# Start-up rework: order of the first loads, early layer-norm on the Vector engine, and the Tensor engine's filler matmuls before the first scores

A Trainium2 kernel in raw Bass, reviewed for correctness before it was run.

## The reference

~~~python
import numpy as np
import jax
import jax.numpy as jnp
def _softmax(x, axis=-1):
    return jax.nn.softmax(x, axis=axis)
def _gelu(x):
    return jax.nn.gelu(x, approximate=True)
def _silu(x):
    return jax.nn.silu(x)
def _sigmoid(x):
    return jax.nn.sigmoid(x)
def _layernorm(x, axis=-1, eps=1e-05):
    m = jnp.mean(x, axis=axis, keepdims=True)
    v = jnp.var(x, axis=axis, keepdims=True)
    return (x - m) / jnp.sqrt(v + eps)
def _scatter_add(tgt, idx, src, axis=0):
    return tgt.at[idx].add(src)
def _segment_sum(src, seg, n):
    return jax.ops.segment_sum(src, seg, n)
kernel_name = 'mk_hybrid_d1_jaxref_r8_9f1d19'
def setup_inputs(seed: int=0):
    np.random.seed(seed)
    _w = jnp.asarray
    def _L0_attn_a_setup():
        import jax, jax.numpy as jnp
        import numpy as np
        HIDDEN = 256
        HEADS = 16
        HEAD_DIM = HIDDEN // HEADS
        key = jax.random.key(seed)
        ks = jax.random.split(key, 9)
        B, S = (1, 512)
        scale = 1.0 / np.sqrt(HIDDEN)
        x = jax.random.normal(ks[0], (B, S, HIDDEN), dtype=jnp.float32)
        Wq = jax.random.normal(ks[1], (HIDDEN, HIDDEN), dtype=jnp.float32) * scale
        Wk = jax.random.normal(ks[2], (HIDDEN, HIDDEN), dtype=jnp.float32) * scale
        Wv = jax.random.normal(ks[3], (HIDDEN, HIDDEN), dtype=jnp.float32) * scale
        Wo = jax.random.normal(ks[4], (HIDDEN, HIDDEN), dtype=jnp.float32) * scale
        bq = jax.random.normal(ks[5], (HIDDEN,), dtype=jnp.float32) * 0.01
        bk = jax.random.normal(ks[6], (HIDDEN,), dtype=jnp.float32) * 0.01
        bv = jax.random.normal(ks[7], (HIDDEN,), dtype=jnp.float32) * 0.01
        bo = jax.random.normal(ks[8], (HIDDEN,), dtype=jnp.float32) * 0.01
        return {'x': x, 'Wq': Wq, 'bq': bq, 'Wk': Wk, 'bk': bk, 'Wv': Wv, 'bv': bv, 'Wo': Wo, 'bo': bo}
    _L0_attn_a_in = _L0_attn_a_setup()
    def _L0_attn_b_setup():
        import jax, jax.numpy as jnp
        import numpy as np
        DECAY = 0.95
        def smear(x, decay):
            a = jnp.full_like(x, decay)
            def combine(c1, c2):
                a1, b1 = c1
                a2, b2 = c2
                return (a1 * a2, a2 * b1 + b2)
            _, y = jax.lax.associative_scan(combine, (a, x), axis=1)
            return y
        key = jax.random.key(seed)
        ks = jax.random.split(key, 5)
        B, S, E, M = (4, 512, 256, 256)
        x = jax.random.normal(ks[0], (B, S, E), dtype=jnp.float32)
        s = 0.02
        Wv = jax.random.normal(ks[1], (E, M), dtype=jnp.float32) * s
        Wg = jax.random.normal(ks[2], (E, M), dtype=jnp.float32) * s
        bg = jnp.zeros((M,), dtype=jnp.float32)
        Wq = jax.random.normal(ks[3], (E, M), dtype=jnp.float32) * s
        bq = jnp.zeros((M,), dtype=jnp.float32)
        Wo = jax.random.normal(ks[4], (M, E), dtype=jnp.float32) * s
        return {'x': x, 'Wv': Wv, 'Wg': Wg, 'bg': bg, 'Wq': Wq, 'bq': bq, 'Wo': Wo}
    _L0_attn_b_in = _L0_attn_b_setup()
    def _L0_ffn_setup():
        import jax, jax.numpy as jnp
        import numpy as np
        B, S, D, H = (4, 256, 256, 1024)
        def fwht(x):
            orig_shape = x.shape
            n = orig_shape[-1]
            x = x.reshape(-1, n)
            h = 1
            while h < n:
                xb = x.reshape(-1, n // (2 * h), 2, h)
                a = xb[:, :, 0, :]
                b = xb[:, :, 1, :]
                x = jnp.stack([a + b, a - b], axis=2).reshape(-1, n)
                h *= 2
            scale = jnp.asarray(1.0 / np.sqrt(n), dtype=x.dtype)
            return (x * scale).reshape(orig_shape)
        key = jax.random.key(seed)
        kx, k1, k2, k3 = jax.random.split(key, 4)
        x = jax.random.normal(kx, (B, S, D), dtype=jnp.float32)
        W1 = jax.random.normal(k1, (H, D), dtype=jnp.float32) * (1.0 / np.sqrt(D))
        W2 = jax.random.normal(k2, (D, H), dtype=jnp.float32) * (1.0 / np.sqrt(H))
        W3 = jax.random.normal(k3, (H, D), dtype=jnp.float32) * (1.0 / np.sqrt(D))
        return {'x': x, 'W1': W1, 'W2': W2, 'W3': W3}
    _L0_ffn_in = _L0_ffn_setup()
    _d = {'L0_attn_a_x': _L0_attn_a_in['x'], 'L0_attn_a_Wq': _L0_attn_a_in['Wq'], 'L0_attn_a_bq': _L0_attn_a_in['bq'], 'L0_attn_a_Wk': _L0_attn_a_in['Wk'], 'L0_attn_a_bk': _L0_attn_a_in['bk'], 'L0_attn_a_Wv': _L0_attn_a_in['Wv'], 'L0_attn_a_bv': _L0_attn_a_in['bv'], 'L0_attn_a_Wo': _L0_attn_a_in['Wo'], 'L0_attn_a_bo': _L0_attn_a_in['bo'], 'L0_attn_b_Wv': _L0_attn_b_in['Wv'], 'L0_attn_b_Wg': _L0_attn_b_in['Wg'], 'L0_attn_b_bg': _L0_attn_b_in['bg'], 'L0_attn_b_Wq': _L0_attn_b_in['Wq'], 'L0_attn_b_bq': _L0_attn_b_in['bq'], 'L0_attn_b_Wo': _L0_attn_b_in['Wo'], 'L0_ffn_W1': _L0_ffn_in['W1'], 'L0_ffn_W2': _L0_ffn_in['W2'], 'L0_ffn_W3': _L0_ffn_in['W3']}
    _x0 = _d['L0_attn_a_x']
    _d['L0_attn_a_x'] = jax.random.normal(jax.random.fold_in(jax.random.key(seed), 1), (4, 512, 256), dtype=_x0.dtype)
    del _x0
    return _d
def reference(L0_attn_a_x, L0_attn_a_Wq, L0_attn_a_bq, L0_attn_a_Wk, L0_attn_a_bk, L0_attn_a_Wv, L0_attn_a_bv, L0_attn_a_Wo, L0_attn_a_bo, L0_attn_b_Wv, L0_attn_b_Wg, L0_attn_b_bg, L0_attn_b_Wq, L0_attn_b_bq, L0_attn_b_Wo, L0_ffn_W1, L0_ffn_W2, L0_ffn_W3):
    def _L0_attn_a_ref(x, Wq, bq, Wk, bk, Wv, bv, Wo, bo):
        import jax, jax.numpy as jnp
        import numpy as np
        HIDDEN = 256
        HEADS = 16
        HEAD_DIM = HIDDEN // HEADS
        B, S, D = x.shape
        H, Hd = (HEADS, HEAD_DIM)
        Q = (x @ Wq.T + bq).reshape(B, S, H, Hd).transpose(0, 2, 1, 3)
        K = (x @ Wk.T + bk).reshape(B, S, H, Hd).transpose(0, 2, 1, 3)
        V = (x @ Wv.T + bv).reshape(B, S, H, Hd).transpose(0, 2, 1, 3)
        scores = jnp.einsum('bhqd,bhkd->bhqk', Q, K) / jnp.sqrt(jnp.float32(Hd))
        attn = jax.nn.softmax(scores, axis=-1)
        out = jnp.einsum('bhqk,bhkd->bhqd', attn, V)
        out = out.transpose(0, 2, 1, 3).reshape(B, S, D)
        return out @ Wo.T + bo
    def _L0_attn_b_ref(x, Wv, Wg, bg, Wq, bq, Wo):
        import jax, jax.numpy as jnp
        import numpy as np
        DECAY = 0.95
        def smear(x, decay):
            a = jnp.full_like(x, decay)
            def combine(c1, c2):
                a1, b1 = c1
                a2, b2 = c2
                return (a1 * a2, a2 * b1 + b2)
            _, y = jax.lax.associative_scan(combine, (a, x), axis=1)
            return y
        scale = jnp.float32(np.sqrt(1.0 - DECAY))
        gate = jax.nn.sigmoid(jnp.einsum('bse,em->bsm', x, Wg) + bg)
        store = jnp.einsum('bse,em->bsm', x, Wv) * gate * scale
        mem = smear(store, DECAY)
        que = jax.nn.sigmoid(jnp.einsum('bse,em->bsm', x, Wq) + bq)
        load = mem * que * scale
        return jnp.einsum('bsm,me->bse', load, Wo)
    def _L0_ffn_ref(x, W1, W2, W3):
        import jax, jax.numpy as jnp
        import numpy as np
        B, S, D, H = (4, 256, 256, 1024)
        def fwht(x):
            orig_shape = x.shape
            n = orig_shape[-1]
            x = x.reshape(-1, n)
            h = 1
            while h < n:
                xb = x.reshape(-1, n // (2 * h), 2, h)
                a = xb[:, :, 0, :]
                b = xb[:, :, 1, :]
                x = jnp.stack([a + b, a - b], axis=2).reshape(-1, n)
                h *= 2
            scale = jnp.asarray(1.0 / np.sqrt(n), dtype=x.dtype)
            return (x * scale).reshape(orig_shape)
        up_gate = jnp.einsum('bsd,hd->bsh', x, W1)
        up_lin = jnp.einsum('bsd,hd->bsh', x, W3)
        hidden = jax.nn.silu(up_gate) * up_lin
        hidden = fwht(hidden)
        out = jnp.einsum('bsh,dh->bsd', hidden, W2)
        return out
    x = L0_attn_a_x
    x = x + _L0_attn_a_ref(_layernorm(x, axis=-1), L0_attn_a_Wq, L0_attn_a_bq, L0_attn_a_Wk, L0_attn_a_bk, L0_attn_a_Wv, L0_attn_a_bv, L0_attn_a_Wo, L0_attn_a_bo)
    x = x + _L0_ffn_ref(_layernorm(x, axis=-1), L0_ffn_W1, L0_ffn_W2, L0_ffn_W3)
    x = x + _L0_attn_b_ref(_layernorm(x, axis=-1), L0_attn_b_Wv, L0_attn_b_Wg, L0_attn_b_bg, L0_attn_b_Wq, L0_attn_b_bq, L0_attn_b_Wo)
    x = x + _L0_ffn_ref(_layernorm(x, axis=-1), L0_ffn_W1, L0_ffn_W2, L0_ffn_W3)
    return x
_drawn_inputs = setup_inputs
def setup_inputs(seed=0):
    import zlib
    import numpy as np
    out = dict(_drawn_inputs(seed))
    spreads = {'L0_attn_b_bg': (0.0, 0.8), 'L0_attn_b_bq': (0.0, 0.8)}
    factors = {'L0_attn_a_bq': 35.527,
     'L0_attn_a_bk': 64.0,
     'L0_attn_a_bv': 4.592,
     'L0_attn_a_bo': 4.596,
     'L0_attn_b_Wv': 8.0,
     'L0_attn_b_Wg': 8.0,
     'L0_attn_b_Wq': 8.0,
     'L0_attn_b_Wo': 8.0}
    for name, (base, spread) in spreads.items():
        noise = np.random.default_rng([zlib.crc32(name.encode()), seed]).standard_normal(out[name].shape)
        drawn = base * np.exp(spread * noise) if base else spread * noise
        out[name] = jnp.asarray(drawn.astype(out[name].dtype))
    for name, factor in factors.items():
        out[name] = (out[name] * factor).astype(out[name].dtype)
    return out
~~~

## The kernel before

This version passed the check below.

Parts that the change does not touch are left out, as marked.

~~~python
from contextlib import ExitStack
import concourse.bass as bass
from concourse import mybir
F32 = mybir.dt.float32
F32R = mybir.dt.float32r
ALU = mybir.AluOpType
ACT = mybir.ActivationFunctionType
AX = mybir.AxisListType
P = 128
BATCH, SEQ, D = 4, 512, 256
HEADS, HD = 16, 16
HID = 1024
TT = SEQ // P
KD = D // P
GROUPS = 4
GH = HEADS // GROUPS
PAIRS = HEADS // 2
FT = HID // P
STEPS = PAIRS * TT
LEAD = 13
LAST_GROUP = BATCH * GROUPS
LN_AT = (0, 2)
QK_AT = (6, 10, 14, 18)
OUT_AT = (8, 16)
V_AT = (22, 26)
MAX_AT = 5
NORM_AT = 24
STAT_AT = 18
PLACE_AT = 29
SPLIT_AT = STEPS - LEAD
HALF = 64
KROWS, MROW = 3 * HD, 3 * HD
ROW_OF = ((0, 0, 1), (0, 1, 0))
LAG = 2
DMA = 16
EPS = 1e-5
DECAY = 0.95
HAD_AT = (4, 5, 6, 8)
FILL = 448
MSCALE = float((1.0 - DECAY) ** 0.5)
QI, KI = 0, 1
QDMAS = 6 * DMA
def build(nc, x, wq, wk, wv, wo, bqk_d, bv, bo, mv_, mg, mq, bgq_d, mo, w1, w2, w3, ident_d, had_d, out):
    ctx = ExitStack()
    with ctx:
        def sb(name, shape, dt=F32):
            return ctx.enter_context(nc.sbuf_tensor(name, shape, dt))
        def sem(name):
            return ctx.enter_context(nc.semaphore(name))
        X = sb("X", [P, BATCH * TT, D])
        XNs = sb("XNs", [P, TT, D])
        xf = sb("xf", [P, KD, SEQ])
        xTh = sb("xTh", [P, 2, KD, SEQ], F32R)
        xTl = sb("xTl", [P, 2, KD, SEQ], F32R)
        ring = sb("ring", [P, 2, 2, PAIRS, SEQ], F32R)
        PR = sb("PR", [P, 8, SEQ])
        Vp = sb("Vp", [P, TT, HEADS, 2 * HD])
        vst = sb("vst", [P, TT, D])
        qf = sb("qf", [P, 2, SEQ])
        qh = sb("qh", [P, 2, SEQ], F32R)
        ql = sb("ql", [P, 2, SEQ], F32R)
        OT = sb("OT", [P, SEQ // 32, 32])
        OTn = sb("OTn", [P, SEQ // 32, 32])
        AOf = sb("AOf", [P, SEQ])
        AOh = sb("AOh", [P, 4, SEQ], F32R)
        AOl = sb("AOl", [P, 4, SEQ], F32R)
        WAh = sb("WAh", [P, 3, KD, D], F32R)
        WAl = sb("WAl", [P, 3, KD, D], F32R)
        WOh = sb("WOh", [P, 2, D], F32R)
        WOl = sb("WOl", [P, 2, D], F32R)
        W2h = sb("W2h", [P, FT, D], F32R)
        W2l = sb("W2l", [P, FT, D], F32R)
        bqk = sb("bqk", [P, 4])
        bgq = sb("bgq", [P, 4])
        bvt = sb("bvt", [P, D])
        bot = sb("bot", [P, D])
        ident = sb("ident", [P, P])
        had = sb("had", [P, P])
        mxr = sb("mxr", [P, 2, 2, 2 * TT])
        ms = sb("ms", [P, 2, 2, 2 * TT])
        mT = sb("mT", [32, P])
        rec = sb("rec", [P, SEQ // 32])
        bst = sb("bst", [P, BATCH * TT, 6])
        mom = sb("mom", [P, BATCH * TT, 2])
        veps = sb("veps", [P, BATCH * TT])
        rstd = sb("rstd", [P, BATCH * TT])
        eps = sb("eps", [P, BATCH * TT])
        mhalf = sb("mhalf", [P, BATCH * TT])
        decay = sb("decay", [P, 1])
        spare = sb("spare", [P, 1])
        PS = ctx.enter_context(nc.psum_tensor("PS", [P, 8, SEQ], F32))
        KQ0, QK0 = 0, 3
        QK_BANK, V_BANK, HAD_BANK = (2, 6, 7, 0), (1, 2), (0, 1, 2, 6)
        OB, MB = PS[:, 6, :], PS[:, 7, :]
        wscr = nc.dram_tensor("weight_scratch", [3, P, KD * HID], F32, kind="Internal").ap()
        W_UP, W_LIN, W_MEM = range(3)
        def parts(slot):
            v = ring[:, :, :, :, :].rearrange("p u q a n -> p (u q a n)")
            n = KD * HID
            return v[:, 2 * slot * n:(2 * slot + 1) * n], v[:, (2 * slot + 1) * n:(2 * slot + 2) * n]
        def quarter(slot, i):
            return tuple(v[:, i * SEQ:(i + 1) * SEQ] for v in parts(slot))
        x_in = [sem(f"x_in{b}") for b in range(BATCH)]
        first_in = [sem(f"first_in{t}") for t in range(TT)]
        first_xns, wq_in, wk_in = (sem(n) for n in ("first_xns", "wq_in", "wk_in"))
        wv_in, wo_in, bias_in, ident_in, const_in, w2_in, ones_in = (
            sem(n) for n in ("wv_in", "wo_in", "bias_in", "ident_in", "const_in", "w2_in", "ones_in"))
        one_done, zero_done, vone_done, pool_init, whi_done, wlo_done, wol_done = (
            sem(n) for n in ("one_done", "zero_done", "vone_done", "pool_init", "whi_done", "wlo_done", "wol_done"))
        had_ready, fly_done, w2h_done, w2l_done = (
            sem(n) for n in ("had_ready", "fly_done", "w2h_done", "w2l_done"))
        bst_done, mom_done, veps_done, rstd_done, xns_ready, lnT_ready, x_f, x_hi, x_lo = (
            sem(n) for n in ("bst_done", "mom_done", "veps_done", "rstd_done", "xns_ready", "lnT_ready", "x_f", "x_hi",
                             "x_lo"))
        qk_ready, qk_f, qk_hi, qk_lo, v_ready, v_copied, vp_ready, bo_added = (
            sem(n) for n in ("qk_ready", "qk_f", "qk_hi", "qk_lo", "v_ready", "v_copied", "vp_ready", "bo_added"))
        ring_in = [sem(f"ring_in{n}") for n in range(4)]
        s1_ready, max_done, mh_done, ml_done, mps_ready, mt_ready, mrow_in = (
            sem(n) for n in ("s1_ready", "max_done", "mh_done", "ml_done", "mps_ready", "mt_ready", "mrow_in"))
        st_ready, exp_done, av_done, ot_done, rec_done, otn_done, aof_ready, aoh_done, aol_done, wo_ready, x_done = (
            sem(n) for n in ("st_ready", "exp_done", "av_done", "ot_done", "rec_done", "otn_done", "aof_ready",
                             "aoh_done", "aol_done", "wo_ready", "x_done"))
        scr_w = [sem(f"scr_w{g}") for g in range(3)]
        w_in = [sem(f"w_in{g}") for g in range(3)]
        lhi_done, llo_done, mem_hi, mem_lo = (sem(n) for n in ("lhi_done", "llo_done", "mem_hi", "mem_lo"))
        g_ready, u_ready, sg_done, hf_done, hh_done, hl_done, y_ready = (
            sem(n) for n in ("g_ready", "u_ready", "sg_done", "hf_done", "hh_done", "hl_done", "y_ready"))
        bg_ready, bq_ready, bv_ready, bsg_done, bsq_done, bst2_done, scan_done, load_done, lh_done, ll_done = (
            sem(n) for n in ("bg_ready", "bq_ready", "bv_ready", "bsg_done", "bsq_done", "bst2_done", "scan_done",
                             "load_done", "lh_done", "ll_done"))
        out_done = sem("out_done")
        def rows(qk, n_part, blk):
            return [slice(HALF * blk + i, HALF * blk + KROWS, 3) for i, p in enumerate(ROW_OF[qk]) if p == n_part]
        def by_half(v, raw):
            if raw:
                return v.rearrange("p (c k b) -> p c b k", b=2, k=HALF)
            return v.rearrange("p k (c n) -> p (k c) n", n=P).rearrange("p c (b k) -> p c b k", b=2)
        def split_tile(b, n, part):
            t, more = ((qh, AOh), (ql, AOl))[part]
            return more[:, n % 2, :] if b == 0 and n > 1 else t[:, n % 2, :]
        def ring_rows(b, n, part):
            mt, qk = n // 2, n % 2
            return [(ring[r, b % 2, qk, 4 * mt:4 * mt + 4, :].bitcast(F32),
                     split_tile(b, n, part)[HALF * blk:HALF * blk + HALF, :].bitcast(F32))
                    for blk in range(2) for r in rows(qk, part, blk)]
        def hadamard_part(j):
            return X[:, 2 * TT + 2 * j:2 * TT + 2 * j + 2, :].rearrange("p t n -> p (t n)")
        block = ctx.enter_context(nc.Block())
        @block.sync
        def _(sp):
            xv = x.rearrange("b (t p) d -> b p t d", p=P)
            for t in range(2):
                sp.dma_start(X[:, t, :], xv[0, :, t, :]).then_inc(first_in[t], DMA)
            sp.dma_start(qf[:, 0, :].rearrange("p (k n) -> p k n", k=KD),
                         wq.rearrange("(k p) n -> p k n", p=P)).then_inc(wq_in, DMA)
            sp.dma_start(ident[:, :], ident_d).then_inc(ident_in, DMA)
            sp.wait_ge(wq_in, DMA)
            sp.dma_start(had[:, :], had_d).then_inc(w2_in, DMA)
            sp.dma_start(PR[:, 0:4, :].rearrange("p a (u n) -> p (a u) n", n=D),
                         w2.rearrange("(f p) n -> p f n", p=P)).then_inc(w2_in, DMA)
            sp.wait_ge(one_done, 1)
            for u in range(2):
                for blk in range(2):
                    r = HALF * blk + MROW
                    sp.dma_start(ring[r:r + 2, u, KI, :, :].bitcast(F32),
                                 AOf[0:2, :].unsqueeze(1).broadcast_to([2, PAIRS, SEQ])).then_inc(ones_in, DMA)
            sp.dma_start(X[:, TT:2 * TT, :], xv[1, :, :, :]).then_inc(x_in[1], DMA)
            sp.dma_start(bvt[:, :], bv.partition_broadcast(P)).then_inc(const_in, DMA)
            sp.dma_start(bot[:, :], bo.partition_broadcast(P)).then_inc(const_in, DMA)
            sp.dma_start(bgq[:, :], bgq_d).then_inc(const_in, DMA)
            def ring_load(b, n):
                for part in range(2):
                    sp.wait_ge((qk_hi, qk_lo)[part], 4 * b + n + 1)
                    for args in ring_rows(b, n, part):
                        sp.dma_start(*args).then_inc(ring_in[n], DMA)
            def max_rows(S):
                b, g = S // GROUPS, S % GROUPS
                sp.wait_ge(mt_ready, S + 1)
                for blk in range(2):
                    r = HALF * blk + MROW
                    sp.dma_start(ring[r:r + 2, b % 2, QI, 2 * g:2 * g + 2, :].bitcast(F32),
                                 mT[16 * blk:16 * blk + 16, :]).then_inc(mrow_in, DMA)
            def weights_in(w):
                sp.wait_ge(scr_w[w], (4 if w == W_MEM else 1) * DMA)
                sp.dma_start(parts(w)[1].bitcast(F32), wscr[w, :, :]).then_inc(w_in[w], DMA)
            def layout(w, j, k, src):
                sp.dma_start(wscr[w, :, j * SEQ:(j + k) * SEQ].rearrange("p (k n) -> p k n", k=KD),
                             src.rearrange("(k p) n -> p k n", p=P)).then_inc(scr_w[w], DMA)
            ring_load(0, 0)
            for n in range(2):
                sp.wait_ge(ring_in[n], QDMAS)
            ring_load(0, 2)
            ring_load(0, 3)
            max_rows(0)
            for b in range(BATCH):
                for s in range(STEPS):
                    if b == 0 and s == 0:
                        layout(W_UP, 0, 4, w1)
                        layout(W_LIN, 0, 4, w3)
                    if b == 0 and s == 15:
                        sp.wait_ge(w2l_done, FT // 2)
                        for c in range(2, BATCH):
                            sp.dma_start(X[:, c * TT:(c + 1) * TT, :], xv[c, :, :, :]).then_inc(x_in[c], DMA)
                    if b == BATCH - 1 and s == 0:
                        sp.wait_ge(st_ready, 2 * STEPS * b)
                        weights_in(W_UP)
                        weights_in(W_LIN)
                    if s % 8 == MAX_AT:
                        S = (STEPS * b + s + LEAD) // 8 - 1
                        if S < LAST_GROUP:
                            max_rows(S)
                    if b == 0 and s == 22:
                        for j, src in enumerate((mv_, mg, mq, mo)):
                            layout(W_MEM, j, 1, src)
                    if b < BATCH - 1:
                        for n in range(4):
                            if s == QK_AT[n] + 2:
                                ring_load(b + 1, n)
            sp.wait_ge(st_ready, 2 * STEPS * BATCH)
            weights_in(W_MEM)
            ov = out.rearrange("b (t p) d -> b p t d", p=P)
            for c in range(BATCH):
                for half in range(2):
                    sp.wait_ge(x_done, 2 * (3 * BATCH + c) + half + 1)
                    sp.dma_start(ov[c, :, 2 * half:2 * half + 2, :], X[:, c * TT + 2 * half:c * TT + 2 * half + 2, :])\
                        .then_inc(out_done, DMA)
            sp.wait_ge(out_done, 2 * DMA * BATCH)
        @block.tensor
        def _(pe):
# ... lines 230 to 277 left out
                mm(PS[:, QK0 + i % 3, :], ring[r:r + KROWS, b % 2, QI, p, t * P:(t + 1) * P],
                   ring[r:r + KROWS, b % 2, KI, p, :], True, True).then_inc(s1_ready, 1)
            def score_kq(K, h):
                b, S, i = K // STEPS, K // 8, K % 8
                kt, p = i // 2, 2 * (S % GROUPS) + i % 2
                j, r = 2 * K + h, HALF * h
                mm(PS[:, KQ0 + j % 3, :], ring[r:r + MROW + 2, b % 2, KI, p, kt * P:(kt + 1) * P],
                   ring[r:r + MROW + 2, b % 2, QI, p, :], True, True).then_inc(st_ready, 1)
            def wait_qk(U, h):
                if U % 16 == 0 and h == 0:
                    b, mt = U // STEPS, U % STEPS // 16
                    pe.wait_ge(ring_in[2 * mt], QDMAS * (b + 1))
                    pe.wait_ge(ring_in[2 * mt + 1], QDMAS * (b + 1))
                if 2 * U + h >= 3:
                    pe.wait_ge(max_done, 2 * U + h - 2)
            def wait_kq(K, h):
                if K % 8 == 0 and h == 0:
                    pe.wait_ge(mrow_in, 2 * DMA * (K // 8 + 1))
                if K == 0 and h == 0:
                    pe.wait_ge(ones_in, 4 * DMA)
                if 2 * K + h >= 3:
                    pe.wait_ge(exp_done, 2 * K + h - 2)
            def weigh_values(a):
                S, kt = a // 4, a % 4
                g = S % GROUPS
                pe.wait_ge(exp_done, 4 * a + 4)
                if kt == 0:
                    pe.wait_ge(vp_ready, S + 1)
                    if S:
                        pe.wait_ge(ot_done, S)
                for j in range(GH):
                    last = mm(OB[32 * j:32 * j + 32, :], Vp[:, kt, GH * g + j, :], PR[:, (4 * a + j) % 8, :],
                              kt == 0, kt == TT - 1)
                last.then_inc(av_done, 1)
            def keep_busy(count, bank, n):
                for _ in range(count):
                    mm(bank[:, 0:n], AOf[:, 0:P], AOf[:, 0:n], True, True)
            pe.wait_ge(one_done, 1)
            keep_busy(7, MB, SEQ)
            pe.wait_ge(ident_in, DMA)
            for t in range(TT):
                pe.wait_ge(first_xns, t + 1)
                for dt in range(KD):
                    last = nc.tensor.transpose(PS[:, dt, t * P:(t + 1) * P], XNs[:, t, dt * P:(dt + 1) * P], ident[:, :])
                    if t == TT - 1:
                        last.then_inc(lnT_ready, 1)
                if t < TT - 1:
                    keep_busy(1, MB, P)
            keep_busy(1, MB, SEQ)
            for n in range(4):
                if n < 2:
                    pe.wait_ge(wlo_done, n + 1)
                project_qk(0, n, range(6), PS[:, QK_BANK[n], :])
            pe.wait_ge(wlo_done, 3)
            for half in range(2):
                if half:
                    pe.wait_ge(qk_lo, 1)
                for part in range(2):
                    project_v(0, half, part, PS[:, V_BANK[half], :])
            keep_busy(6, PS[:, 5, :], SEQ)
            pe.wait_ge(qk_hi, 4)
            pe.wait_ge(qk_lo, 4)
            for U in range(LEAD):
                for h in range(2):
                    wait_qk(U, h)
                    score_qk(U, h)
                if U == 4:
                    pe.wait_ge(fly_done, 3)
                    pe.wait_ge(v_copied, 2)
                if U in HAD_AT:
                    j = HAD_AT.index(U)
                    mm(PS[:, HAD_BANK[j], :], had[:, :], PR[:, 4 + j, :], True, True).then_inc(had_ready, 1)
                elif U < 8:
                    keep_busy(1, MB, FILL)
                else:
                    pe.wait_ge(w2h_done, 3)
                    keep_busy(1, PS[:, 2, :], FILL)
                if U == 8:
                    pe.wait_ge(ml_done, 1)
                    nc.tensor.transpose(MB[0:32, 0:P], ms[:, :, :, :].rearrange("p a b k -> p (a b k)"), ident[:, :])\
                        .then_inc(mps_ready, 1)
            pe.wait_ge(w2h_done, FT // 2)
            def shared_bank(K, b, s):
                more, turned = b < BATCH - 1, K + LEAD
                for dt in range(KD):
                    if s == LN_AT[dt]:
                        pe.wait_ge(xns_ready, b + 1)
                        if dt == 0:
                            pe.wait_ge(mt_ready, min(GROUPS * b + 1, LAST_GROUP))
                        else:
                            pe.wait_ge(x_f, 2 * b + 1)
                        ln_transpose(dt, MB)
                if s % 8 == MAX_AT:
                    S = turned // 8 - 1
                    if S < LAST_GROUP:
                        pe.wait_ge(ml_done, S + 1)
                        pe.wait_ge(mt_ready, S)
                        if s // 8 == 0:
                            pe.wait_ge(x_f, 2 * (b + 1))
                        elif s // 8 == 1 and more:
                            pe.wait_ge(qk_f, 4 * b + 2)
                        elif s // 8 == 1:
                            pe.wait_ge(x_done, 2 * b - 1)
                        elif s // 8 == 2 and more:
                            pe.wait_ge(qk_f, 4 * b + 4)
                        elif s // 8 == 2:
                            pe.wait_ge(x_done, 2 * b)
                        elif more:
                            pe.wait_ge(v_copied, 2 * (b + 2))
                        nc.tensor.transpose(MB[0:32, 0:P], ms[:, :, :, :].rearrange("p a b k -> p (a b k)"),
                                            ident[:, :]).then_inc(mps_ready, 1)
                for n in range(4):
                    if s == QK_AT[n] and more:
                        if n == 0:
                            pe.wait_ge(mt_ready, turned // 8)
                        elif n == 2:
                            pe.wait_ge(mt_ready, turned // 8)
                        elif b:
                            pe.wait_ge(x_done, 2 * b - 1 + n // 2)
# ... lines 397 to 532 left out
        def _(act):
# ... lines 534 to 546 left out
            def qk_split(b, n):
                act.wait_ge(qk_f, 4 * (b - 1) + n + 1)
                act.wait_ge(ring_in[(n + 2) % 4], QDMAS * (b + (n > 1)))
                hi(qh[:, n % 2, :], qf[:, n % 2, :]).then_inc(qk_hi, 1)
            def v_evacuate(b, half, bank=MB):
# ... lines 552 to 570 left out
            for i in range(2):
                act.wait_ge((wq_in, wk_in)[i], DMA)
                hi(by_half(WAh[:, i, :, :], False), by_half(qf[:, i, :], True)).then_inc(whi_done, 1)
            act.wait_ge(wv_in, DMA)
# ... lines 575 to 579 left out
            for n in range(4):
# ... lines 581 to 583 left out
                if n == 1:
                    for part, ready in ((0, qk_hi), (1, qk_lo)):
                        act.wait_ge(ready, 2)
                        for args in ring_rows(0, 1, part):
                            act.dma_start(*args).then_inc(ring_in[1], DMA)
            for half in range(2):
                v_evacuate(0, half, PS[:, V_BANK[half], :])
            for n in range(2):
                act.wait_ge(ring_in[n], QDMAS)
            for e in range(2):
                for j in range(GH):
# ... lines 595 to 657 left out
            def mem_chunk(n, par):
# ... lines 659 to 662 left out
                def gate(m):
                    sigmoid(PR[:, m, :], PS[:, 3 * m + 1, :], bgq[:, m:m + 1], bg_ready, m, bsg_done)
                def query(m):
                    sigmoid(PR[:, 2 + m, :], PS[:, 3 * m + 2, :], bgq[:, 2 + m:3 + m], bq_ready, m, bsq_done)
                def load_hi(m):
                    act.wait_ge(load_done, KD * c0 + m + 1)
# ... lines 669 to 671 left out
                gate(1)
                load_hi(0)
                for dt in range(KD):
                    ln_evacuate(n + BATCH + 1, dt, PS[:, 6 + dt, :])
                for dt in range(KD):
                    ln_hi(n + BATCH + 1, dt, 1 - par)
                query(1)
                load_hi(1)
            act.wait_ge(const_in, 3 * DMA)
            for c in range(BATCH):
                ffn_chunk(c, c, c % 2, False)
            for c in range(BATCH):
                mem_chunk(BATCH + c, c % 2)
            for c in range(BATCH):
                ffn_chunk(2 * BATCH + c, BATCH + c, c % 2, c == BATCH - 1)
        @block.vector
        def _(dve):
            def pause():
                nc.vector.memset(spare[:, :], 0.0)
            def tile_statistics(x_tile, column):
                return nc.vector.bn_stats(bst[:, column, :], X[:, x_tile, :])
            def moments(n0, count, n):
                dve.wait_ge(bst_done, n)
                pause()
                for t in range(count):
                    last = nc.vector.bn_aggr(mom[:, n0 + t, :], bst[:, n0 + t, :])
                last.then_inc(mom_done, 1)
            def statistics(X0, n0, count, n):
                for t in range(count):
                    last = tile_statistics(X0 + t, n0 + t)
                last.then_inc(bst_done, 1)
                moments(n0, count, n)
            def normalise_tile(x_tile, column, t):
                return nc.vector.tensor_scalar(XNs[:, t, :], X[:, x_tile, :], mom[:, column:column + 1, 0],
                                               rstd[:, column:column + 1], ALU.subtract, ALU.mult)
            def normalise(X0, n0, L):
                if L:
                    dve.wait_ge(lnT_ready, 2 * L)
                for t in range(TT):
                    last = normalise_tile(X0 + t, n0 + t, t)
                last.then_inc(xns_ready, 1)
            def lo(dst, src, h):
                return nc.vector.tensor_tensor(dst, src, h.bitcast(F32), ALU.subtract)
            def row_max(U, h):
                S, p, t = U // 8, U // TT % 2, U % TT
                i, blk = 2 * U + h, 1 - h
                dve.wait_ge(s1_ready, i + 1)
                if U % 8 == 0 and h == 0 and S >= 2:
                    dve.wait_ge(ml_done, S - 1)
                nc.vector.tensor_reduce(mxr[:, S % 2, blk, TT * p + t:TT * p + t + 1], PS[:, QK0 + i % 3, :], AX.X,
                                        ALU.max, negate=True).then_inc(max_done, 1)
            nc.vector.memset(AOf[:, :], 1.0).then_inc(one_done, 1)
            nc.vector.memset(OTn[:, :, :], 0.0).then_inc(zero_done, 1)
            nc.vector.memset(decay[:, :], DECAY)
            for t in range(TT):
                dve.wait_ge(first_in[t], DMA)
                last = tile_statistics(t, t)
            last.then_inc(bst_done, 1)
            moments(0, TT, 1)
            for i in range(2):
                dve.wait_ge(whi_done, i + 1)
                lo(by_half(WAl[:, i, :, :], False), by_half(qf[:, i, :], True), by_half(WAh[:, i, :, :], False))\
                    .then_inc(wlo_done, 1)
                if i == 0:
                    dve.wait_ge(rstd_done, 1)
                    for t in range(TT):
                        normalise_tile(t, t, t).then_inc(first_xns, 1)
            for dt in range(KD):
                dve.wait_ge(x_hi, dt + 1)
                lo(xTl[:, 0, dt, :], PS[:, dt, :], xTh[:, 0, dt, :]).then_inc(x_lo, 1)
            dve.wait_ge(whi_done, 3)
            lo(WAl[:, 2, :, :].rearrange("p k n -> p (k n)"), xf[:, 0, :],
               WAh[:, 2, :, :].rearrange("p k n -> p (k n)")).then_inc(wlo_done, 1)
            dve.wait_ge(bias_in, 2 * DMA)
            for n in range(4):
                if n == 2:
                    dve.wait_ge(x_in[1], DMA)
                    statistics(TT, TT, TT, 2)
                dve.wait_ge(qk_hi, n + 1)
                nc.vector.scalar_tensor_tensor(split_tile(0, n, 1), PS[:, QK_BANK[n], :], bqk[:, n:n + 1],
                                               split_tile(0, n, 0).bitcast(F32), ALU.add, ALU.subtract)\
                    .then_inc(qk_lo, 1)
            for U in range(LEAD):
                for h in range(2):
                    row_max(U, h)
            def transpose_out(S):
                dve.wait_ge(av_done, 4 * S + 4)
                if S:
                    dve.wait_ge(otn_done, S)
                else:
                    dve.wait_ge(wol_done, 1)
                nc.vector.transpose(OT[:, :, :].rearrange("p a c -> p (a c)"), OB).then_inc(ot_done, 1)
            def reciprocal_sum(S):
                dve.wait_ge(ot_done, S + 1)
                nc.vector.reciprocal(rec[:, :], OT[:, :, HD]).then_inc(rec_done, 1)
            def transpose_back(S):
                dve.wait_ge(otn_done, S + 1)
                if S > 1:
                    dve.wait_ge(aol_done, S // 2)
                nc.vector.transpose(AOf[:, :], OTn[:, :, :].rearrange("p a c -> p (a c)")).then_inc(aof_ready, 1)
            def add_attention(b, half, bank=MB):
                dve.wait_ge(wo_ready, 2 * b + half + 1)
                dve.wait_ge(bo_added, b + 1)
                v = X[:, TT * b + 2 * half:TT * b + 2 * half + 2, :].rearrange("p t n -> p (t n)")
                nc.vector.tensor_tensor(v, v, bank, ALU.add).then_inc(x_done, 1)
            def w_split_hi(w, i):
                if i == 0:
                    dve.wait_ge(w_in[w], DMA)
                h, raw = quarter(w, i)
                nc.vector.tensor_copy(h, raw.bitcast(F32)).then_inc(lhi_done, 1)
            for K in range(STEPS * BATCH):
                b, s = K // STEPS, K % STEPS
                for h in range(2):
                    if K + LEAD < STEPS * BATCH:
                        row_max(K + LEAD, h)
                    if b and h == 0:
                        for half in range(2):
                            if s == OUT_AT[half] + 1:
                                add_attention(b - 1, half)
                S = K // 8 - 1
                if S >= 0:
                    if s % 8 == 1:
                        transpose_out(S)
                    if s % 8 == 2:
                        reciprocal_sum(S)
                    if s % 8 == 4 and S % 2:
# ... lines 798 to 800 left out
                if b < BATCH - 1 and STAT_AT <= s < STAT_AT + 4:
                    t, c = s - STAT_AT, (b + 2) % BATCH
                    if t == 0 and c:
                        dve.wait_ge(x_in[c], DMA)
                    elif t == 0:
                        dve.wait_ge(x_done, 2)
# ... lines 807 to 811 left out
                if b < BATCH - 1 and NORM_AT <= s < NORM_AT + 4:
                    t, c = s - NORM_AT, (b + 2) % BATCH
                    if t == 0:
                        dve.wait_ge(rstd_done, (3, 4, 5)[b])
                        dve.wait_ge(lnT_ready, 2 * (b + 2))
                    done = normalise_tile(TT * c + t, TT * c + t, t)
                    if t == 3:
                        done.then_inc(xns_ready, 1)
                if b == BATCH - 1 and SPLIT_AT <= s < SPLIT_AT + 8:
                    w_split_hi((s - SPLIT_AT) // 4, (s - SPLIT_AT) % 4)
            S = LAST_GROUP - 1
# ... lines 823 to 827 left out
            def ffn_chunk(n, f0, c4, X0, last, split_mem=False, prepared=False):
                for f in range(FT):
# ... lines 830 to 842 left out
                    if f == 3 and not last:
                        dve.wait_ge(rstd_done, n + 6)
                        normalise(X0, 0, n + BATCH + 1)
                    if split_mem and f == 5:
# ... lines 847 to 858 left out
            def mem_chunk(n, c4, X0, X1):
                c0 = n - BATCH
                for m in range(KD):
# ... lines 862 to 866 left out
                    dve.wait_ge(bst2_done, KD * c0 + m + 1)
                    nc.vector.tensor_tensor_scan(mem, decay[:, 0:1].broadcast_to([P, SEQ]), store, 0.0, ALU.mult, ALU.add)\
                        .then_inc(scan_done, 1)
                    if m == 0:
                        dve.wait_ge(rstd_done, n + 6)
                        normalise(X0, 0, n + BATCH + 1)
                    dve.wait_ge(scan_done, KD * c0 + m + 1)
# ... lines 874 to 892 left out
        def _(pool):
            def reciprocal_deviation(n0, count, n):
                pool.wait_ge(mom_done, n)
                nc.gpsimd.tensor_tensor(veps[:, n0:n0 + count], mom[:, n0:n0 + count, 1], eps[:, n0:n0 + count], ALU.add)\
                    .then_inc(veps_done, 1)
                pool.wait_ge(veps_done, n)
                nc.gpsimd.tensor_tensor(rstd[:, n0:n0 + count], veps[:, n0:n0 + count], mhalf[:, n0:n0 + count], ALU.pow)\
                    .then_inc(rstd_done, 1)
            def lo(dst, src, h):
                return nc.gpsimd.tensor_tensor(dst, src, h.bitcast(F32), ALU.subtract)
            def normalise_tile(x_tile, column, t):
                return nc.gpsimd.tensor_scalar(XNs[:, t, :], X[:, x_tile, :], mom[:, column:column + 1, 0],
                                               rstd[:, column:column + 1], ALU.subtract, ALU.mult)
# ... lines 906 to 919 left out
            def place_values(b, g):
# ... lines 921 to 924 left out
                nc.gpsimd.tensor_tensor(Vp[:, :, GH * g:GH * (g + 1), 0:HD],
                                        vst[:, :, cs].rearrange("p t (h c) -> p t h c", c=HD),
                                        bvt[:, cs].rearrange("p (h c) -> p h c", c=HD).unsqueeze(1)
                                        .broadcast_to([P, TT, GH, HD]), ALU.add).then_inc(vp_ready, 1)
            def divide(S):
# ... lines 930 to 933 left out
                nc.gpsimd.tensor_tensor(OTn[:, :, c:c + HD], OT[:, :, 0:HD],
                                        rec[:, :].unsqueeze(2).broadcast_to([P, SEQ // 32, HD]), ALU.mult)\
                    .then_inc(otn_done, 1)
            def output_lo(n):
                pool.wait_ge(aoh_done, n)
                lo(AOl[:, 2 + (n - 1) % 2, :], AOf[:, :], AOh[:, 2 + (n - 1) % 2, :]).then_inc(aol_done, 1)
            def add_bo(b):
                pool.wait_ge(*((xns_ready, b) if b else (first_xns, TT)))
                v = X[:, TT * b:TT * (b + 1), :]
                nc.gpsimd.tensor_tensor(v, v, bot[:, :].unsqueeze(1).broadcast_to([P, TT, D]), ALU.add).then_inc(bo_added, 1)
            nc.gpsimd.memset(mhalf[:, :], -0.5)
            nc.gpsimd.memset(eps[:, :], EPS).then_inc(pool_init, 1)
# ... lines 946 to 948 left out
            reciprocal_deviation(0, TT, 1)
            pool.wait_ge(w2_in, 2 * DMA)
            for st in range(3):
                r = 1 << st
# ... lines 953 to 959 left out
                nc.gpsimd.tensor_tensor(dst[:, :, 1, :], src[:, :, 0, :], src[:, :, 1, :], ALU.subtract).then_inc(fly_done, 1)
            pool.wait_ge(const_in, 3 * DMA)
            pool.wait_ge(vone_done, 1)
            for g in range(GROUPS):
                place_values(0, g)
            pool.wait_ge(rstd_done, 2)
            pool.wait_ge(lnT_ready, 2)
            for t in range(TT):
                last = normalise_tile(TT + t, TT + t, t)
            last.then_inc(xns_ready, 1)
            split_max(0)
# ... lines 971 to 1017 left out
def kernel(**inputs):
# ... lines 1019 to 1026 left out
    bqk = np.stack([a["attn_a_bq"][order].reshape(KD, P), a["attn_a_bk"][order].reshape(KD, P)], 1).reshape(2 * KD, P).T
    bgq = np.concatenate([a["attn_b_bg"].reshape(KD, P), a["attn_b_bq"].reshape(KD, P)]).T
    had = np.ones((1, 1), np.float32)
    while had.shape[0] < P:
        had = np.block([[had, had], [had, -had]])
    arrays = {
        "x": a["attn_a_x"], "wq": a["attn_a_Wq"].T[:, order], "wk": a["attn_a_Wk"].T[:, order],
        "wv": a["attn_a_Wv"].T, "wo": wo.reshape(GROUPS, P, D), "bqk_d": bqk, "bgq_d": bgq, "bv": a["attn_a_bv"], "bo": a["attn_a_bo"],
        "mv_": a["attn_b_Wv"], "mg": a["attn_b_Wg"], "mq": a["attn_b_Wq"], "mo": a["attn_b_Wo"], "w1": a["ffn_W1"].T, "w2": a["ffn_W2"].T,
        "w3": a["ffn_W3"].T, "ident_d": np.eye(P, dtype=np.float32), "had_d": had.astype(np.float32),
    }
    arrays = {k: np.ascontiguousarray(v) for k, v in arrays.items()}
    nc = bacc.Bacc("TRN2", target_bir_lowering=False, num_devices=1)
    args = {k: nc.dram_tensor(f"in_{k}", v.shape, mb.dt.from_np(v.dtype), kind="ExternalInput").ap()
            for k, v in arrays.items()}
    args["out"] = nc.dram_tensor("out_0", [BATCH, SEQ, D], F32, kind="ExternalOutput").ap()
# ... lines 1043 to 1046 left out
~~~

## The change

The change shortens the kernel's start. The sync queue issues its independent loads without first waiting for `wq_in` or `one_done`, and the Vector engine normalises the first batch before it splits the query and key weights. The Tensor engine's fixed block of six filler matmuls is replaced by shorter bursts paced by the landing of the first ring rows, so that the array stays busy while those rows arrive. The per-step filler width drops from 448 to 384 columns.

~~~diff
--- before.py
+++ after.py
@@ -35,9 +35,9 @@
 DMA = 16
 EPS = 1e-5
 DECAY = 0.95
 HAD_AT = (4, 5, 6, 8)
-FILL = 448
+FILL = 384
 MSCALE = float((1.0 - DECAY) ** 0.5)
 QI, KI = 0, 1
 QDMAS = 6 * DMA
 def build(nc, x, wq, wk, wv, wo, bqk_d, bv, bo, mv_, mg, mq, bgq_d, mo, w1, w2, w3, ident_d, had_d, out):
@@ -153,22 +153,21 @@
                 sp.dma_start(X[:, t, :], xv[0, :, t, :]).then_inc(first_in[t], DMA)
             sp.dma_start(qf[:, 0, :].rearrange("p (k n) -> p k n", k=KD),
                          wq.rearrange("(k p) n -> p k n", p=P)).then_inc(wq_in, DMA)
             sp.dma_start(ident[:, :], ident_d).then_inc(ident_in, DMA)
-            sp.wait_ge(wq_in, DMA)
-            sp.dma_start(had[:, :], had_d).then_inc(w2_in, DMA)
             sp.dma_start(PR[:, 0:4, :].rearrange("p a (u n) -> p (a u) n", n=D),
                          w2.rearrange("(f p) n -> p f n", p=P)).then_inc(w2_in, DMA)
+            sp.dma_start(had[:, :], had_d).then_inc(w2_in, DMA)
+            sp.dma_start(X[:, TT:2 * TT, :], xv[1, :, :, :]).then_inc(x_in[1], DMA)
+            sp.dma_start(bvt[:, :], bv.partition_broadcast(P)).then_inc(const_in, DMA)
+            sp.dma_start(bot[:, :], bo.partition_broadcast(P)).then_inc(const_in, DMA)
+            sp.dma_start(bgq[:, :], bgq_d).then_inc(const_in, DMA)
             sp.wait_ge(one_done, 1)
             for u in range(2):
                 for blk in range(2):
                     r = HALF * blk + MROW
                     sp.dma_start(ring[r:r + 2, u, KI, :, :].bitcast(F32),
                                  AOf[0:2, :].unsqueeze(1).broadcast_to([2, PAIRS, SEQ])).then_inc(ones_in, DMA)
-            sp.dma_start(X[:, TT:2 * TT, :], xv[1, :, :, :]).then_inc(x_in[1], DMA)
-            sp.dma_start(bvt[:, :], bv.partition_broadcast(P)).then_inc(const_in, DMA)
-            sp.dma_start(bot[:, :], bo.partition_broadcast(P)).then_inc(const_in, DMA)
-            sp.dma_start(bgq[:, :], bgq_d).then_inc(const_in, DMA)
             def ring_load(b, n):
                 for part in range(2):
                     sp.wait_ge((qk_hi, qk_lo)[part], 4 * b + n + 1)
                     for args in ring_rows(b, n, part):
@@ -333,9 +332,11 @@
                 if half:
                     pe.wait_ge(qk_lo, 1)
                 for part in range(2):
                     project_v(0, half, part, PS[:, V_BANK[half], :])
-            keep_busy(6, PS[:, 5, :], SEQ)
+            for n, landed, count in ((0, 4, 2), (0, 6, 2), (1, 4, 1)):
+                pe.wait_ge(ring_in[n], landed * DMA)
+                keep_busy(count, PS[:, 5, :], SEQ)
             pe.wait_ge(qk_hi, 4)
             pe.wait_ge(qk_lo, 4)
             for U in range(LEAD):
                 for h in range(2):
@@ -727,16 +728,15 @@
                 dve.wait_ge(first_in[t], DMA)
                 last = tile_statistics(t, t)
             last.then_inc(bst_done, 1)
             moments(0, TT, 1)
+            dve.wait_ge(rstd_done, 1)
+            for t in range(TT):
+                normalise_tile(t, t, t).then_inc(first_xns, 1)
             for i in range(2):
                 dve.wait_ge(whi_done, i + 1)
                 lo(by_half(WAl[:, i, :, :], False), by_half(qf[:, i, :], True), by_half(WAh[:, i, :, :], False))\
                     .then_inc(wlo_done, 1)
-                if i == 0:
-                    dve.wait_ge(rstd_done, 1)
-                    for t in range(TT):
-                        normalise_tile(t, t, t).then_inc(first_xns, 1)
             for dt in range(KD):
                 dve.wait_ge(x_hi, dt + 1)
                 lo(xTl[:, 0, dt, :], PS[:, dt, :], xTh[:, 0, dt, :]).then_inc(x_lo, 1)
             dve.wait_ge(whi_done, 3)
~~~

## The check

The check is the build for the chip, then a run in the instruction-level simulator with its race detector on. The run must end, and the outputs must be finite and agree with the reference within bounds. The ways it can end:

A. it passes
B. a data race: two accesses to the same memory (SBUF, PSUM or DRAM) that nothing orders, a PSUM bank conflict among them
C. a semaphore race: a wait that different increments can meet, or an increment or clear that is not ordered with a wait and can change what the wait sees
D. deadlock or hang: instructions wait on each other for ever, whether the build finds the cycle, the simulator stops, or the run times out
E. NaN or inf turns up in an output or on the way
F. wrong values: finite, but they differ from the reference by more than the check allows
G. a read of memory that was never written or still holds another tile's data, or an access out of bounds
H. the build refuses the kernel: no space, an operand or instruction that the hardware rules do not allow, or a check of the builder such as low-precision accumulation
I. the chip stops the program with an error

## The review, before the run

**Sync queue order.** The removed `sp.wait_ge(wq_in, DMA)` guarded only time. `had`, `PR[:, 0:4, :]`, `X[:, TT:2 * TT, :]`, `bvt`, `bot` and `bgq` do not overlap `qf`, and no earlier writer of them is visible.
- `w2_in` still receives two increments and Pool waits for `2 * DMA`, so swapping `had` and `w2` is harmless.
- `const_in` is still waited on at `3 * DMA`.
- `x_in[1]` has one DMA and one threshold.
- The broadcast DMAs that read `AOf` still follow `sp.wait_ge(one_done, 1)`.

**Vector order.** `normalise_tile(t, t, t)` now runs before both `WAl` splits.
- It needs `mom` and `rstd`. The wait on `rstd_done` follows Pool's `veps_done`, which follows `mom_done`, so both are covered.
- Pool's `add_bo(0)` waits for `first_xns` at TT, so it cannot overwrite X early.
- `wlo_done` still counts 1, 2, 3. The Tensor engine waits `wlo_done, n + 1` before using each weight.
- The ACT weight splits wait on `wq_in` and `wk_in`. Nothing visible makes them depend on a later Vector step, so no cycle appears.

**FILL.** `keep_busy(1, MB, FILL)` and the bank 2 filler now write 384 columns. Nothing consumes the filler results. The later transpose into `MB[0:32, 0:P]` writes its own columns.

**Bank 5 filler.** Five full-width matmuls replace six, all by the Tensor engine. They come before the scores reuse banks 3 to 5. Their `AOf` input is not overwritten until `transpose_back`, far later and ordered through `av_done`.

**New waits on `ring_in`.** This place deserves the least trust. With `ROW_OF = ((0, 0, 1), (0, 1, 0))` and two blocks, part 0 of either n gives 2 × 2 = 4 DMAs and part 1 gives 2 × 1 = 2. Each n therefore has six DMAs on one semaphore, which totals 96.

The loop waits for `ring_in[0]` at 64, then 96, then `ring_in[1]` at 64. All three are reachable, because `qk_hi` and `qk_lo` for n = 0 and 1 follow from projections already issued. A deadlock is therefore ruled out.

The thresholds of 64 are meant as "part 0 has landed". The two part 1 DMAs go out as soon as `qk_lo` reaches n + 1, and `ring_load` does not wait for part 0 to land first. For n = 0 the Tensor engine has itself already passed `pe.wait_ge(qk_lo, 1)`. The fifth and sixth DMAs may thus be in flight while the wait at 64 is pending. Any mixture of the six can supply 64, and nothing orders the last two increments after the wait.

The Trainium skill's DMA page says that completion is not FIFO per issuing engine. It also says that two in-flight DMAs sharing a semaphore can satisfy an intermediate threshold before the earlier one has landed.

Every DMA wait visible in the earlier version asks for all increments that can be outstanding on its semaphore. Examples are `QDMAS * (b + 1)`, `ones_in` at `4 * DMA`, and `mrow_in` at two DMAs per group, where the next group is issued only after the wait. Separate semaphores such as `first_in[t]` and `x_in[b]` keep to that rule, and the two new waits at 64 break it.

No data depends on these partial waits. The fillers read only `AOf`, and `wait_qk` later demands the full 96 on both semaphores before `score_qk`. Values should therefore be right and no memory race follows. The open question is whether the detector rejects the ambiguous wait itself. If it treats DMAs of one issuing queue as completing in order, the version passes. If it treats them as independent, it reports a semaphore race on `ring_in[0]` or `ring_in[1]`.

Chances: A 0.33, B 0.02, C 0.61, D 0.01, E 0.005, F 0.01, G 0.005, H 0.005, I 0.005.

Forecast: C

## The result

The version failed with a semaphore race.

~~~text
SemaphoreRace: PE (I-355) waits for semaphore $146 ring_in0 >= 64, which can be met by SP (I-68) (incremented it to 16), SP (I-69) (incremented it to 32), SP (I-70) (incremented it to 48), SP (I-71) (incremented it to 64) and also by SP (I-70) (incremented it to 48), SP (I-71) (incremented it to 64), SP (I-73) (incremented it to 80), SP (I-74) (incremented it to 96): on hardware the wait may pass after either.
~~~

## The repair

A later version passed the same check. Against the failing version:

~~~diff
--- before.py
+++ after.py
@@ -327,21 +327,21 @@
                 if n < 2:
                     pe.wait_ge(wlo_done, n + 1)
                 project_qk(0, n, range(6), PS[:, QK_BANK[n], :])
             pe.wait_ge(wlo_done, 3)
             for half in range(2):
                 if half:
                     pe.wait_ge(qk_lo, 1)
                 for part in range(2):
                     project_v(0, half, part, PS[:, V_BANK[half], :])
-            for n, landed, count in ((0, 4, 2), (0, 6, 2), (1, 4, 1)):
-                pe.wait_ge(ring_in[n], landed * DMA)
-                keep_busy(count, PS[:, 5, :], SEQ)
+            keep_busy(2, PS[:, 5, :], SEQ)
+            pe.wait_ge(ring_in[0], QDMAS)
+            keep_busy(3, PS[:, 5, :], SEQ)
             pe.wait_ge(qk_hi, 4)
             pe.wait_ge(qk_lo, 4)
             for U in range(LEAD):
                 for h in range(2):
                     wait_qk(U, h)
                     score_qk(U, h)
                 if U == 4:
                     pe.wait_ge(fly_done, 3)
                     pe.wait_ge(v_copied, 2)
~~~

## Why

The fault is in the new filler loop on the Tensor engine: `for n, landed, count in ((0, 4, 2), (0, 6, 2), (1, 4, 1)):` with `pe.wait_ge(ring_in[n], landed * DMA)`. Its first trip waits for `ring_in[0]` at 4 × 16 = 64. That wait is meant as "the four part 0 DMAs have landed".

The semaphore cannot express that. `ring_load(0, 0)` sends both parts on one semaphore through `sp.dma_start(*args).then_inc(ring_in[n], DMA)`. With `ROW_OF` at `(0, 0, 1)` for even n and two blocks, part 0 gives four DMAs and part 1 gives two. The total is 6 × 16 = 96, which is `QDMAS`.

Part 1 is held back only by `sp.wait_ge((qk_hi, qk_lo)[part], 4 * b + n + 1)`, which for n = 0 is `qk_lo >= 1`. Nothing makes it wait for part 0 to land. The Tensor engine has passed `pe.wait_ge(qk_lo, 1)` in the second `project_v` half before it reaches the filler. By then all six DMAs may be in flight.

The message fits this count. I-68 to I-71 are four increments that reach 64 in issue order, and I-73 and I-74 bring the count to 80 and 96. Any four of the six supply 64. The tool names two such sets: 68, 69, 70, 71 and 70, 71, 73, 74. In the second set the wait passes although two part 0 DMAs, I-68 and I-69, have not landed.

The second trip, `ring_in[0]` at 6 × 16 = 96, needs all six increments and is exact. The third trip, `ring_in[1]` at 64, has the same shape as the first. Its six DMAs go out on the ACT queue, four after `qk_hi` and two after `act.wait_ge(ready, 2)` on `qk_lo`. The message names only `ring_in0`, so no run shows a report for this trip.

The repair drops both waits at 64 and keeps one, `pe.wait_ge(ring_in[0], QDMAS)`. Only the full set of six can reach that value. The next increments of `ring_in[0]` come from `ring_load(1, 0)`, which needs `qk_hi >= 5` and so a projection of the next batch, later in Tensor engine order. The set that meets the wait is therefore unique.

This cures the fault rather than hiding it, because the wait now means one thing. The price is coarser pacing. The first two fillers run unpaced, and `ring_in[1]` no longer paces any of the bank 5 fillers.

The filler count has nothing to do with the fault: 2 + 2 + 1 and 2 + 3 are both five. `FILL = 384`, the reordered loads on the sync queue and the earlier `normalise_tile` loop are also unrelated. The repair leaves them as they were, and that version passed.

A version that kept the early pacing could, for example, give the part 0 rows a separate semaphore. That is not run. The evidence does not settle whether such finer pacing would save time.

## On a chip

The ambiguity is real on the chip: the skill's "DMA: Bandwidth & Descriptors" page says that completion is not FIFO per issuing engine and that DMAs in flight on one semaphore can fill an intermediate count for each other. By the code, only timing would change, because the fillers read `AOf` and write bank 5 before the scores overwrite it, and `wait_qk` still asks for `QDMAS` on `ring_in[0]` and `ring_in[1]` before the first scores. No chip run is shown.

## The review in hindsight

The forecast was right, and the cause it named is the one the tool reports. The deciding step was to count the DMAs behind the threshold: "part 0 of either n gives 2 × 2 = 4 DMAs and part 1 gives 2 × 1 = 2". It then asked what holds the last two back and found that "`ring_load` does not wait for part 0 to land first".

The note that the Tensor engine had already passed `pe.wait_ge(qk_lo, 1)` closed the remaining way out, since part 1 is free to be issued by then. Separating "no data depends on these partial waits" from the ambiguity of the wait kept the choice away from wrong values and memory races.

The question it left open, whether the detector treats DMAs of one issuing queue as completing in order, is answered by the message for this wait: here it does not. One small gap is that the review discusses `ring_in[1]` beside `ring_load` without saying that batch 0's n = 1 rows are issued from the ACT queue. The same argument holds there.

## What to carry to other kernels

When a change adds a wait at an intermediate value of a DMA semaphore, list every DMA that may be in flight on it at that moment. If their increments, added to those already landed, can exceed the threshold, and nothing holds the later ones back until the earlier ones have landed or the wait has passed, the wait does not say which of them has landed, even when one queue issued them all in order. Consider waiting for the full count, or giving the early group its own semaphore, and make the same list again for the new wait. This holds for waits that only pace filler work too: here nothing read the awaited data at that point, and the check still refused the wait.
